# A change to a kernel

A Trainium2 kernel in raw Bass. Each change is traced through the code before it is run; then its result is given, and at the end why.

## The inputs

From the reference program:

~~~python
kernel_name = 'mk_gnn_resnorm_d1_gnn_r64_b60282'
_drawn_inputs = setup_inputs
def setup_inputs(seed: int=0):
    np.random.seed(seed)
    _w = jnp.asarray
    def _rec_inputs():
        import jax
        import jax.numpy as jnp
        _gk = jax.random.key(seed)
        x = -0.0002117 + 1 * jax.random.normal(jax.random.fold_in(_gk, 1), (100000, 256), jnp.float32)
        src = jax.random.randint(jax.random.fold_in(_gk, 2), (25000,), 0, 100000, jnp.int32)
        dst = jax.random.randint(jax.random.fold_in(_gk, 3), (25000,), 0, 100000, jnp.int32)
        _o = jnp.argsort(dst, stable=True)
        src = src[_o]
        dst = dst[_o]
        edge_weight = jax.random.uniform(jax.random.fold_in(_gk, 12), (25000,), jnp.float32, 0.0, 0.03125)
        return (x, src, dst, edge_weight)
    x, src, dst, edge_weight = _rec_inputs()
    def _L0_gnn_setup():
        import jax, jax.numpy as jnp
        import numpy as np
        N_NODES = 100000
        N_EDGES = 50000
        D_IN = 256
        N_BLOCKS = 4
        D_OUT = 256
        def _spmm(edge_src, edge_dst, edge_weight, feats, n_nodes):
            msgs = edge_weight[:, None] * feats[edge_src]
            return jax.ops.segment_sum(msgs, edge_dst, num_segments=n_nodes)
        key = jax.random.key(seed)
        ks = jax.random.split(key, 6)
        x = jax.random.normal(ks[0], (N_NODES, D_IN), dtype=jnp.float32)
        edge_src = jax.random.randint(ks[1], (N_EDGES,), 0, N_NODES, dtype=jnp.int32)
        edge_dst = jax.random.randint(ks[2], (N_EDGES,), 0, N_NODES, dtype=jnp.int32)
        edge_weight = jax.random.uniform(ks[3], (N_EDGES,), dtype=jnp.float32) / 32.0
        stdv_w = 1.0 / np.sqrt(D_OUT)
        shared_weight = jax.random.uniform(ks[4], (D_IN * N_BLOCKS, D_OUT), minval=-stdv_w, maxval=stdv_w, dtype=jnp.float32)
        stdv_b = 1.0 / np.sqrt(D_OUT)
        output_bias = jax.random.uniform(ks[5], (D_OUT,), minval=-stdv_b, maxval=stdv_b, dtype=jnp.float32)
        return {'x': x, 'edge_src': edge_src, 'edge_dst': edge_dst, 'edge_weight': edge_weight, 'shared_weight': shared_weight, 'output_bias': output_bias}
    _L0_gnn_all = _L0_gnn_setup()
    _L0_gnn_in = {k: v for k, v in _L0_gnn_all.items() if k in ('shared_weight', 'output_bias')}
    del _L0_gnn_all
    return {'x': x, 'src': src, 'dst': dst, 'edge_weight': edge_weight, 'L0_gnn_shared_weight': _L0_gnn_in['shared_weight'], 'L0_gnn_output_bias': _L0_gnn_in['output_bias']}
def setup_inputs(seed=0):
    import zlib
    import numpy as np
    out = dict(_drawn_inputs(seed))
    spreads = {}
    factors = {'edge_weight': 25.137}
    for name, (base, spread) in spreads.items():
        noise = np.random.default_rng([zlib.crc32(name.encode()), seed]).standard_normal(out[name].shape)
        drawn = base * np.exp(spread * noise) if base else spread * noise
        out[name] = jnp.asarray(drawn.astype(out[name].dtype))
    for name, factor in factors.items():
        out[name] = (out[name] * factor).astype(out[name].dtype)
    return out
~~~

## The kernel

This version passes the check below. Parts that the changes do not touch are left out, as marked.

~~~python
def gnn_program(nc, x, src, dst, edge_weight, weight, bias, out):
    import concourse.bass as bass
    from concourse import mybir
    from contextlib import ExitStack
    f32, i32 = mybir.dt.float32, mybir.dt.int32
    ALU = mybir.AluOpType
    ACT = mybir.ActivationFunctionType
    N, D = x.shape
    E = src.shape[0]
    P = 128
    KC = D // P
    BLOCKS = weight.shape[0] // D
    EPS = 1e-5
    RPP = 4
    UROWS = P * RPP
    UNITS = N // UROWS
    TAIL_ROWS = N - UNITS * UROWS
    TAIL_RPP = 2
    TAIL_P = TAIL_ROWS // TAIL_RPP
    assert TAIL_P * TAIL_RPP == TAIL_ROWS and TAIL_P % 16 == 0
    RING = 3
    BODIES = UNITS // RING
    assert BODIES * RING == UNITS
    EPT = P - 1
    G = 4
    TILES = -(-E // EPT)
    TILES += -TILES % (2 * G)
    GROUPS = TILES // G
    FULL = E // EPT
    REST = E - FULL * EPT
    SLOTS = 2 * P
    assert 0 < REST < EPT and P < FULL < SLOTS - 1 and TILES <= SLOTS
    A_START = 3
    A_END = A_START + GROUPS
    B_START = A_END + 2
    B_GROUPS = BODIES - B_START
    TABLE_OPS = 8
    STEPS = TILES // TABLE_OPS
    LISTED = A_START + STEPS
    assert STEPS * TABLE_OPS == TILES and LISTED + STEPS == A_END
    HALF = TABLE_OPS // 2
    MATCHED = TABLE_OPS // G
    MATCHES = G + 1
    KEYED = FULL + 1
    ABSENT = 1 << 23
    CROWS = TILES * P
    CB = 2 * G
    C_BODIES_MAX = TILES // CB
    C_BODIES_MIN = B_GROUPS * G // CB + 1
    assert B_GROUPS * G % CB == 0
    FIELDS = 4
    v_dram = nc.dram_tensor("v_rows", (CROWS, D), f32).ap()
    list_dram = nc.dram_tensor("packed_edges", (TILES * P, FIELDS), f32).ap()
    c2_list_dram = nc.dram_tensor("c2_list_rows", (CROWS, D), f32).ap()
    keys_out2_dram = nc.dram_tensor("keys_out2", (SLOTS * P,), f32).ap()
    c_dram = [nc.dram_tensor(f"c{n}_rows", (CROWS, D), f32).ap() for n in (1, 2)]
    tail_keys_dram = nc.dram_tensor("tail_keys", (SLOTS, P), f32).ap()
    keys_out_dram = nc.dram_tensor("keys_out", (SLOTS * P,), f32).ap()
    ctx = ExitStack()
    with ctx:
        def sb(name, shape, dt=f32):
            return ctx.enter_context(nc.sbuf_tensor(name, shape, dt))
        def pb(name):
            return ctx.enter_context(nc.psum_tensor(name, [P, 2 * D], f32))
        def sem(name):
            return ctx.enter_context(nc.semaphore(name))
        def sems(name, n):
            return [sem(f"{name}{k}") for k in range(n)]
# ... lines 69 to 86 left out
        ROWS = 2 * G
# ... lines 88 to 104 left out
        tail_node = sb("tail_node", [P, SLOTS], i32)
# ... lines 106 to 131 left out
        tailx_idx = [sb(f"tailx_idx{k}", [P, G], i32) for k in range(2)]
        tailo_idx = [sb(f"tailo_idx{k}", [P, G], i32) for k in range(2)]
# ... lines 134 to 155 left out
        tail_x = [x_ring[0][:, k * D:(k + 1) * D] for k in range(G)]
# ... lines 157 to 159 left out
        co = [o_ring[0][:, k * D:(k + 1) * D] for k in range(G)]
# ... lines 161 to 241 left out
        tailo_staged = sem("tailo_staged")
        tailx_in = sems("tailx_in", G)
# ... lines 244 to 255 left out
        scattered = sems("scattered", G)
        ctx.enter_context(nc.allow_non_contiguous_dma(reason="a few hundred single keys and four-byte table entries"))
        block = ctx.enter_context(nc.Block())
        def until(eng, s, value):
            if not isinstance(value, int) or value > 0:
                eng.wait_ge(s, value)
        def body_count(eng):
            eng.wait_ge(bodies_ready, 1)
            return eng.value_load(more_bodies[0:1, 0:1], min_val=0, max_val=C_BODIES_MAX - C_BODIES_MIN) + C_BODIES_MIN
        def phase_c_tiles(n_bodies):
            return TILES + CB * n_bodies
        PAIRS = 2 * UNITS + 1
        def unit_rows(ap, u):
            return ap[bass.ds(u * UROWS, UROWS), :].rearrange("(p r) d -> p (r d)", r=RPP)
        tail_rows = [ap[UNITS * UROWS:N, :].rearrange("(p r) d -> p (r d)", r=TAIL_RPP) for ap in (x, out)]
        @block.sync
        def _(sp):
            def as_column(ap):
                return ap.rearrange("(t o) -> t o", o=1)
# ... lines 275 to 281 left out
            for table, ap in ((dst_i, dst), (src_i, src), (w_l, edge_weight)):
# ... lines 283 to 285 left out
                sp.dma_start(table[FULL - P:FULL - P + 1, 1, 1:1 + REST],
                             ap[FULL * EPT:E].rearrange("(o c) -> o c", o=1)).then_inc(edges_loaded, 16)
            whole = dst[0:FULL * EPT].rearrange("(t c) -> t c", c=EPT)
            sp.dma_start(dst_i[1:P, 0, 0:1], whole[0:P - 1, EPT - 1:EPT]).then_inc(edges_loaded, 16)
            sp.dma_start(dst_i[0:FULL - P + 1, 1, 0:1], whole[P - 1:FULL, EPT - 1:EPT]).then_inc(edges_loaded, 16)
            sp.dma_start(next_i[:, 0, 0:EPT], whole[0:P, :]).then_inc(edges_loaded, 16)
            sp.dma_start(next_i[0:FULL - P, 1, 0:EPT], whole[P:FULL, :]).then_inc(edges_loaded, 16)
            sp.dma_start(next_i[FULL - P:FULL - P + 1, 1, 0:REST],
                         dst[FULL * EPT:E].rearrange("(o c) -> o c", o=1)).then_inc(edges_loaded, 16)
            sp.dma_start(next_i[:, 0, EPT:P], whole[1:P + 1, 0:1]).then_inc(edges_loaded, 16)
            sp.dma_start(next_i[0:FULL - P - 1, 1, EPT:P], whole[P + 1:FULL, 0:1]).then_inc(edges_loaded, 16)
            sp.dma_start(next_i[FULL - P - 1:FULL - P, 1, EPT:P],
                         as_column(dst[FULL * EPT:FULL * EPT + 1])).then_inc(edges_loaded, 16)
            sp.dma_start(list_dram.rearrange("(p c) f -> p (c f)", p=P), list_blank).then_inc(table_blank, 16)
            def load_unit(u, k):
                sp.wait_ge(xT_psum, 2 * u + 2)
                sp.dma_start(x_ring[k][:, :], unit_rows(x, u + RING)).then_inc(x_loaded[k], 16)
            def store_unit(u, k):
                sp.wait_ge(normed, u + 1)
                sp.dma_start(unit_rows(out, u), o_ring[k][:, :]).then_inc(stored[k], 16)
            def store_half(g, half, table=c_dram[0], before=0):
                sp.wait_ge(sum_copied, G * g + G * before + 2 * half + 2)
                sp.dma_start(table[bass.ds(g * (G * P) + 2 * half * P, 2 * P), :].rearrange("(k p) d -> p k d", p=P),
                             sums[0][:, 2 * half:2 * half + 2, :]).then_inc(halves_stored[half], 16)
            def blank_v(g):
                sp.dma_start(v_dram[bass.ds(g * (G * P), G * P), :].rearrange("(p r) d -> p (r d)", r=G),
                             bias4[:, :]).then_inc(v_blank, 16)
                sp.dma_start(c_dram[1][bass.ds(g * (G * P), G * P), :].rearrange("(p r) d -> p (r d)", r=G),
                             zeros).then_inc(c2_blank, 16)
            def load_keys(g):
                until(sp, keys_loaded, 16 * g)
                sp.dma_start(keys_out[:, bass.ds(g * (G * P), G * P)],
                             keys_out_dram[bass.ds(g * (G * P), G * P)].partition_broadcast(P)).then_inc(keys_loaded, 16)
            def dense_unit(i, k):
                u = RING * i + k
                load_unit(u, k)
                if not isinstance(u, int) or u >= RING:
                    store_unit(u - RING, k)
# ... lines 324 to 336 left out
            def body_a(i, last):
                g = i - A_START
                for k in range(RING):
                    dense_unit(i, k)
                    if k == 0 and not last:
                        load_keys(g + 1)
                    if k == 1:
                        blank_v(g)
                        store_half(g, 0)
                store_half(g, 1)
# ... lines 347 to 350 left out
            def load_keys2(g):
                until(sp, keys2_loaded, 16 * g)
                sp.dma_start(keys_out[:, bass.ds(g * (G * P), G * P)],
                             keys_out2_dram[bass.ds(g * (G * P), G * P)].partition_broadcast(P)).then_inc(keys2_loaded, 16)
# ... lines 355 to 357 left out
            sp.wait_ge(packed_blank, 1)
            rows = list_dram[0:TILES * EPT, :].rearrange("(t c) f -> t c f", c=EPT)
            sp.dma_start(packed[:, 0, 1:P, :], rows[0:P, :, :]).then_inc(packed_loaded, 16)
            sp.dma_start(packed[0:TILES - P, 1, 1:P, :], rows[P:TILES, :, :]).then_inc(packed_loaded, 16)
            sp.dma_start(packed[1:P, 0, 0, 0:1], rows[0:P - 1, EPT - 1, 0:1]).then_inc(packed_loaded, 16)
            sp.dma_start(packed[0:TILES - P, 1, 0, 0:1], rows[P - 1:TILES - 1, EPT - 1, 0:1]).then_inc(packed_loaded, 16)
            sp.dma_start(packed_next[:, 0:1], rows[1:P + 1, 0, 0:1]).then_inc(packed_loaded, 16)
            sp.dma_start(packed_next[0:TILES - P - 1, 1:2], rows[P + 1:TILES, 0, 0:1]).then_inc(packed_loaded, 16)
# ... lines 366 to 375 left out
            def body_b(i, last):
                g = i - B_START
                for k in range(RING):
                    u = RING * i + k
                    if not last:
                        load_unit(u, k)
                    elif k == 0:
# ... lines 383 to 387 left out
                    if k == 1:
                        store_half(g, 0, c2_list_dram, GROUPS)
                store_half(g, 1, c2_list_dram, GROUPS)
            with sp.Fori(B_START, BODIES - 1) as i:
                body_b(i, False)
            body_b(BODIES - 1, True)
            for u in range(UNITS - RING, UNITS):
                store_unit(u, u % RING)
            sp.wait_ge(normed, UNITS + 1)
            sp.dma_start(tail_rows[1], o_ring[0][0:TAIL_P, 0:TAIL_RPP * D]).then_inc(stored[0], 16)
            n_bodies = body_count(sp)
            with sp.Fori(B_GROUPS, 2 * n_bodies - 1) as g:
                load_keys2(g + 1)
                for half in range(2):
                    store_half(g, half, c2_list_dram, GROUPS)
            for half in range(2):
                store_half(2 * n_bodies - 1, half, c2_list_dram, GROUPS)
            for half in range(2):
                sp.wait_ge(halves_stored[half], n_bodies * 32 + 16 * GROUPS)
            def body_c(j):
                for k in range(CB):
                    n = CB * j + k
                    until(sp, t_psum, n - G + 1)
                    sp.dma_start(own_c2[k % G], c2_list_dram[bass.ds(n * P, P), :]).then_inc(own_loaded[k % G], 16)
            body_c(0)
            with sp.Fori(1, n_bodies) as j:
                body_c(j)
            for k in range(G):
                sp.wait_ge(v_scattered[k], n_bodies * (16 * CB // G))
            def body_d(j):
                for k in range(CB):
                    n = CB * j + k
                    until(sp, ta_psum, n - G + 1)
                    sp.dma_start(c1_in[k % G], c_dram[0][bass.ds(n * P, P), :]).then_inc(c1_loaded[k % G], 16)
                    until(sp, cy_copied, n - G + 1)
                    sp.dma_start(v_in[k % G], v_dram[bass.ds(n * P, P), :]).then_inc(v_loaded[k % G], 16)
            body_d(0)
            with sp.Fori(1, TILES // CB) as j:
                body_d(j)
            for k in range(RING):
                sp.wait_ge(stored[k], 16 * (BODIES + (k == 0)))
            for k in range(G):
                sp.wait_ge(scattered[k], 16 * GROUPS)
        @block.gpsimd
        def _(pool):
            pool.memset(ident[:, :], 0.0).then_inc(consts, 1)
            pool.wait_ge(consts, 1)
            pool.affine_select(out=ident[:, :], in_=ident[:, :], compare_op=ALU.not_equal, fill=1.0,
                               base=0, pattern=[[-1, P]], channel_multiplier=1).then_inc(identity_ready, 1)
            pool.iota(place_number, [[1, P]], base=0, channel_multiplier=0,
                      allow_small_or_imprecise_dtypes=True).then_inc(numbers_ready, 1)
            pool.iota(row_r[:, :, :], [[P * P, 2], [1, P]], base=0, channel_multiplier=P,
                      allow_small_or_imprecise_dtypes=True).then_inc(numbers_ready, 1)
            pool.iota(body_starts[:, :], [[CB * EPT, C_BODIES_MAX]], base=0, channel_multiplier=0,
                      allow_small_or_imprecise_dtypes=True).then_inc(numbers_ready, 1)
            pool.memset(ones[:, :], 1.0).then_inc(consts, 1)
            pool.memset(below[:, :], 1.0).then_inc(consts, 1)
            pool.memset(below_tile[:, :, :], 1.0).then_inc(consts, 1)
            pool.wait_ge(consts, 4)
            pool.affine_select(out=below[:, :], in_=below[:, :], compare_op=ALU.is_gt, fill=0.0,
                               base=0, pattern=[[1, P]], channel_multiplier=-1).then_inc(numbers_ready, 1)
            pool.affine_select(out=below_tile[:, :, :], in_=below_tile[:, :, :], compare_op=ALU.is_gt, fill=0.0,
                               base=0, pattern=[[-P, 2], [1, SLOTS]], channel_multiplier=-1).then_inc(numbers_ready, 1)
            nought = pool.alloc_register("nought")
            bound = pool.alloc_register("bound")
            pool.reg_mov(nought, 0)
            def limit(rows):
                pool.reg_add(bound, nought, rows - 1)
            def gather(dest, table, rows, index, s):
                pool.indirect_dma_start(dest, None, table, bass.IndirectOffsetOnAxis(ap=index, axis=0),
                                        bounds_check=bound, oob_is_err=False).then_inc(s, 16)
            def scatter(table, source, index, s):
                pool.indirect_dma_start(table, bass.IndirectOffsetOnAxis(ap=index, axis=0), source, None,
                                        bounds_check=bound, oob_is_err=False).then_inc(s, 16)
            def gather_a(g, k):
                pool.wait_ge(gather_staged, G * g + k + 1)
                limit(N)
                if not isinstance(g, int) or g > 0:
                    pool.wait_ge(summed, G * g - G + k + 1)
                    limit(N)
                gather(rows_in[k][:, :], x[:, :], N, gather_idx[0][:, k:k + 1], gathered[k])
            def gather_b(g, k):
                pool.wait_ge(gather_staged, G * g + (TILES + k + 1))
                limit(CROWS)
                pool.wait_ge(summed, G * g + (TILES - G + k + 1))
                limit(CROWS)
                gather(rows_in[k][:, :], c_dram[0][:, :], CROWS, gather_idx[0][:, k:k + 1], gathered[k])
            def scatter_c2(g, k):
                pool.wait_ge(c2_idx_staged, G * g + k + 1)
                limit(CROWS)
                pool.wait_ge(sum_copied, G * g + (TILES + k + 1))
                limit(CROWS)
                scatter(c_dram[1][:, :], sums[0][:, k, :], tailo_idx[0][:, k:k + 1], c2_scattered[k])
            def group_b(g, last=False):
                for k in range(G):
                    if not last:
                        gather_b(g + 1, k)
                    if k:
                        scatter_c2(g, k - 1)
                scatter_c2(g, G - 1)
# ... lines 488 to 501 left out
            def body_a(i, step):
                for k in range(G):
                    table_ops(i, step, range(MATCHED * k, MATCHED * k + MATCHED))
                    if step != "pack, last":
                        gather_a(i - A_START + 1, k)
# ... lines 507 to 512 left out
            with pool.Fori(A_START + 1, LISTED) as i:
                body_a(i, "look up")
            with pool.Fori(LISTED, A_END - 1) as i:
                body_a(i, "pack")
            body_a(A_END - 1, "pack, last")
            for half in range(2):
                pool.wait_ge(halves_stored[half], 16 * GROUPS)
                limit(CROWS)
            pool.wait_ge(c2_blank, 16 * GROUPS)
            limit(CROWS)
            for k in range(G):
                gather_b(0, k)
            group_b(0)
            with pool.Fori(1, B_GROUPS) as g:
                group_b(g)
            n_bodies = body_count(pool)
            with pool.Fori(B_GROUPS, 2 * n_bodies - 1) as g:
                group_b(g)
            group_b(2 * n_bodies - 1, True)
            for half in range(2):
                pool.wait_ge(halves_stored[half], n_bodies * 32 + 16 * GROUPS)
            for k in range(G):
                pool.wait_ge(c2_scattered[k], n_bodies * 32)
            pool.wait_ge(v_blank, 16 * GROUPS)
            pool.wait_ge(normed, UNITS + 1)
            for k in range(RING):
                pool.wait_ge(stored[k], 16 * (BODIES + (k == 0)))
            C_TILES = phase_c_tiles(n_bodies)
            LAG = 6
            def scatter_v(n, group, late):
                pool.wait_ge(v_copied, n + 1)
                limit(CROWS)
                pool.wait_ge(v_staged, group + 1)
                limit(CROWS)
                scatter(v_dram[:, :], v_out[late % G], tailo_idx[late // G][:, late % G:late % G + 1],
                        v_scattered[late % G])
            def body_c(j):
                for k in range(CB):
                    n = CB * j + k
                    if k % G == 0:
                        pool.wait_ge(gather_staged, C_TILES + (G + k // G + 1) + 2 * j)
                        limit(CROWS)
                    pool.wait_ge(summed, C_TILES + (k - ROWS + 1) + CB * j)
                    limit(CROWS)
                    gather(rows_in[k][:, :], c_dram[1][:, :], CROWS, gather_idx[k // G][:, k % G:k % G + 1],
                           gathered[k])
                    if not isinstance(j, int) or k >= LAG:
                        scatter_v(n - LAG, 2 * j + (k - LAG) // G, (k - LAG) % CB)
            body_c(0)
            with pool.Fori(1, n_bodies) as j:
                body_c(j)
            for k in range(CB - LAG, CB):
                scatter_v(CB * n_bodies - CB + k, 2 * n_bodies - 2 + k // G, k)
            def scatter_out(n, group, late):
                pool.wait_ge(cnormed, n + 1)
                limit(N)
                pool.wait_ge(tailo_staged, group + 1)
                limit(N)
                scatter(out[:, :], co[late % G], tailo_idx[late // G][:, late % G:late % G + 1], scattered[late % G])
            def body_d(j):
                for k in range(CB):
                    n = CB * j + k
                    if k % G == 0:
                        pool.wait_ge(tailx_staged, 2 * j + k // G + 1)
                        limit(N)
                    until(pool, ta_psum, n - G + 1)
                    limit(N)
                    gather(tail_x[k % G], x[:, :], N, tailx_idx[k // G][:, k % G:k % G + 1], tailx_in[k % G])
                    if not isinstance(j, int) or k >= LAG:
                        scatter_out(n - LAG, 2 * j + (k - LAG) // G, (k - LAG) % CB)
            body_d(0)
            with pool.Fori(1, TILES // CB) as j:
                body_d(j)
            for n in range(TILES - LAG, TILES):
                scatter_out(n, n // G, n % CB)
        @block.scalar
        def _(act):
            def copy_xT(p, k, rows=P):
                act.wait_ge(xT_psum, p + 1)
                until(act, y_psum, p - 1)
                view = [t[:, :].rearrange("p (q c) -> p q c", c=P)[:, :, 0:rows] for t in (xT[k % 2], ps_xT[k % 2])]
                act.copy(view[0], view[1]).then_inc(xT_copied, 1)
            def roots(u, slot, rows=P, tiles=RPP):
                act.wait_ge(var_ready, u + 1)
                act.activation(std[slot][0:rows, 0:tiles], mean_var[slot][0:rows, 0:tiles, 1], ACT.Sqrt,
                               bias=eps[0:rows, :]).then_inc(std_ready, 1)
            def normalise(u, slot, turn, half, rows=P):
                if half == 0:
                    act.wait_ge(shift_ready, u + 1)
                    until(act, stored[slot], 16 * turn)
                for r in (2 * half, 2 * half + 1):
                    last = act.activation(o_ring[slot][0:rows, r * D:(r + 1) * D], y_ring[slot][0:rows, r * D:(r + 1) * D],
                                          ACT.Identity, bias=shift[slot][0:rows, r:r + 1],
                                          scale=rstd[slot][0:rows, r:r + 1])
                if half == 1 or rows < P:
                    last.then_inc(normed, 1)
            def await_sum(e, carried):
                if carried:
                    act.wait_ge(carry_ready, e + 2)
                else:
                    act.wait_ge(summed, e + 1)
            def copy_sum(e, k, uses, carried, scatters=None):
                await_sum(e, carried)
                if k % 2 == 0:
                    until(act, halves_stored[k // 2], 16 * uses)
                if scatters is not None:
                    until(act, c2_scattered[k], 16 * scatters)
                act.copy(sums[0][:, k, :], ps_sum[k % 2][:, 0:D]).then_inc(sum_copied, 1)
            def pair(i, k):
                copy_xT(2 * RING * i + k, k % 2)
                unit_steps(i, k)
            def unit_steps(i, k):
                u, slot, half = RING * i + k // 2, k // 2, k % 2
                if half == 0 and (not isinstance(u, int) or u >= 3):
                    normalise(u - 3, slot, i - 1, 1)
                if half == 1 and (not isinstance(u, int) or u >= 1):
                    roots(u - 1, (slot - 1) % RING)
                if half == 1 and (not isinstance(u, int) or u >= 2):
                    normalise(u - 2, (slot - 2) % RING, i - (slot < 2), 0)
            def count_tiles(step, ks):
                for k in ks:
                    last = act.activation(sign_out[k], first_keys, ACT.Sign, scale=-1.0,
                                          bias=source_key[:, bass.ds(TABLE_OPS * step + k, 1)],
                                          accum_out=signs[:, bass.ds(TABLE_OPS * step + k, 1)])
                if ks[-1] == TABLE_OPS - 1:
                    last.then_inc(signs_ready, 1)
# ... lines 639 to 664 left out
            body_a(B_START, False, True)
            with act.Fori(B_START + 1, BODIES) as i:
                body_a(i, False, True)
            copy_xT(2 * UNITS, 0, TAIL_P)
# ... lines 669 to 676 left out
            n_bodies = body_count(act)
            with act.Fori(B_GROUPS, 2 * n_bodies) as g:
                for k in range(G):
                    copy_sum(TILES + G * g + k, k, g + GROUPS, k < G - 1, g)
            for half in range(2):
                act.wait_ge(halves_stored[half], n_bodies * 32 + 16 * GROUPS)
            for k in range(G):
                act.wait_ge(c2_scattered[k], n_bodies * 32)
            C_TILES = phase_c_tiles(n_bodies)
            def body_c(j):
                for k in range(CB):
                    n = CB * j + k
                    await_sum(C_TILES + n, k < CB - 1)
                    until(act, t_psum, n - G + 1)
                    act.copy(sums[0][:, k % G, :], ps_sum[k % 2][:, 0:D]).then_inc(sum_copied, 1)
                    act.wait_ge(t_psum, n + 1)
                    until(act, v_psum, n - 1)
                    act.copy(xT[k % 2][:, :], ps_xT[k % 2][:, :]).then_inc(t_copied, 1)
            body_c(0)
            with act.Fori(1, n_bodies) as j:
                body_c(j)
            act.wait_ge(normed, UNITS + 1)
            act.wait_ge(v_psum, n_bodies * CB)
            def c_roots(n, k):
                act.wait_ge(cvar_ready, n + 1)
                act.activation(cstd[k % G][:, :], cmv[k % G][:, 1:2], ACT.Sqrt, bias=eps[:, :]).then_inc(cstd_ready, 1)
            def c_normalise(n, k, turn):
                act.wait_ge(cshift_ready, n + 1)
                until(act, scattered[k % G], 16 * turn)
                act.activation(co[k % G], cy[k % G], ACT.Identity, bias=cshift[k % G][:, :],
                               scale=crstd[k % G][:, :]).then_inc(cnormed, 1)
            def d_tile(n, j, k):
                act.wait_ge(ta_psum, n + 1)
                until(act, cy_psum, n - 1)
                act.copy(xT[k % 2][:, :], ps_xT[k % 2][:, :]).then_inc(ta_copied, 1)
                if not isinstance(n, int) or n >= 2:
                    c_roots(n - 2, (k - 2) % G)
                if not isinstance(n, int) or n >= 3:
                    c_normalise(n - 3, (k - 3) % G, j - (k < 3))
            for n in range(2 * G):
                d_tile(n, n // G, n % G)
            with act.Fori(2, GROUPS) as j:
                for k in range(G):
                    d_tile(G * j + k, j, k)
            c_roots(TILES - 2, (TILES - 2) % G)
            c_normalise(TILES - 3, (TILES - 3) % G, GROUPS - 1)
            c_roots(TILES - 1, (TILES - 1) % G)
            c_normalise(TILES - 2, (TILES - 2) % G, GROUPS - 1)
            c_normalise(TILES - 1, (TILES - 1) % G, GROUPS - 1)
        @block.tensor
        def _(pe):
            pe.wait_ge(identity_ready, 1)
            pe.wait_ge(w0_ready, KC)
            def turn_pair(p, k, i, rows=P):
                slot, half = k // 2, k % 2
                if half == 0:
                    pe.wait_ge(x_loaded[slot], 16 * i + 16)
                until(pe, xT_copied, p - 1)
                for r in range(2):
                    for c in range(KC):
                        at = (2 * half + r) * D + c * P
                        q = r * KC + c
                        last = pe.transpose(ps_xT[half][:, q * P:q * P + rows], x_ring[slot][0:rows, at:at + P],
                                            ident[0:rows, 0:rows])
                return last.then_inc(xT_psum, 1)
            def multiply_part(p, half, q, rows=P):
                if q == 0:
                    pe.wait_ge(xT_copied, p + 1)
                    until(pe, y_copied, p - 1)
                r, c = q // KC, q % KC
                last = pe.matmul(ps_y[half][0:rows, r * D:(r + 1) * D], xT[half][:, q * P:q * P + rows],
                                 w_sb[:, c, :], start=c == 0, stop=c == KC - 1)
                if q == 2 * KC - 1:
                    last.then_inc(y_psum, 1)
            def multiply_pair(p, half, rows=P):
                for q in range(2 * KC):
                    multiply_part(p, half, q, rows)
            def sum_tile(e, k, row):
                pe.wait_ge(sel_ready, e + 1)
                pe.wait_ge(carry_ready, e + 1)
                until(pe, sum_copied, e - 1)
                pe.matmul(ps_sum[k % 2][:, 0:D], sel[k % G][:, :], rows_in[row][:, :],
                          start=True, stop=True).then_inc(summed, 1)
            def body_a(i, tiles, b=False):
                for k in range(2 * RING):
                    p = 2 * RING * i + k
                    turn_pair(p, k, i)
                    if not isinstance(p, int) or p >= 1:
                        multiply_pair(p - 1, (k - 1) % 2)
                    if tiles and k >= 2:
                        e = TILES + G * (i - B_START) if b else G * (i - A_START)
                        sum_tile(e + (k - 2), k - 2, k - 2)
            def turn_lists(lists, done):
                for q, rows in enumerate(lists):
                    for h in range(2):
                        at = (2 * (q % 2) + h) * P
                        last = pe.transpose(ps_list[q // 2][:, at:at + P], rows[h], ident[:, :])
                last.then_inc(done, 1)
# ... lines 775 to 797 left out
            last.then_inc(based, 1)
            with pe.Fori(LISTED, A_END) as i:
                body_a(i, True)
            body_a(A_END, False)
# ... lines 802 to 804 left out
            body_a(A_END + 1, False)
            with pe.Fori(B_START, BODIES) as i:
                body_a(i, True, True)
            turn_pair(2 * UNITS, 0, BODIES, TAIL_P)
            multiply_pair(2 * UNITS - 1, 1)
            multiply_pair(2 * UNITS, 0, rows=TAIL_P)
            n_bodies = body_count(pe)
            with pe.Fori(B_GROUPS, 2 * n_bodies) as g:
                for k in range(G):
                    sum_tile(TILES + G * g + k, k, k)
            C_TILES = phase_c_tiles(n_bodies)
            pe.wait_ge(xT_copied, PAIRS)
            pe.wait_ge(y_copied, PAIRS)
            def turn_rows(banks, rows, done):
                for r, part in enumerate(rows):
                    for c in range(KC):
                        q = r * KC + c
                        last = pe.transpose(banks[:, q * P:(q + 1) * P], part[:, c * P:(c + 1) * P], ident[:, :])
                last.then_inc(done, 1)
            def multiply(k, first, done):
                for q in range(2 * KC):
                    last = pe.matmul(ps_y[k % 2][:, 0:D], xT[k % 2][:, q * P:(q + 1) * P], w_sb[:, first + q, :],
                                     start=q == 0, stop=q == 2 * KC - 1)
                last.then_inc(done, 1)
            def multiply_v(n, k):
                pe.wait_ge(t_copied, n + 1)
                until(pe, v_copied, n - 1)
                multiply(k, 2 * KC, v_psum)
            def body_c(j):
                for k in range(CB):
                    n = CB * j + k
                    sum_tile(C_TILES + n, k, k)
                    if not isinstance(n, int) or n > 0:
                        multiply_v(n - 1, k - 1)
                    pe.wait_ge(own_loaded[k % G], 32 * j + 16 * (k // G) + 16)
                    pe.wait_ge(sum_copied, C_TILES + n + 1)
                    until(pe, t_copied, n - 1)
                    turn_rows(ps_xT[k % 2], (own_c2[k % G], sums[0][:, k % G, :]), t_psum)
            body_c(0)
            with pe.Fori(1, n_bodies) as j:
                body_c(j)
            multiply_v(CB * n_bodies - 1, CB - 1)
            pe.wait_ge(t_copied, CB * n_bodies)
            pe.wait_ge(v_copied, CB * n_bodies)
            def multiply_d(n, k):
                pe.wait_ge(ta_copied, n + 1)
                until(pe, cy_copied, n - 1)
                multiply(k, 0, cy_psum)
            def body_d(j):
                for k in range(G):
                    n = G * j + k
                    pe.wait_ge(tailx_in[k], 16 * j + 16)
                    pe.wait_ge(c1_loaded[k], 16 * j + 16)
                    until(pe, ta_copied, n - 1)
                    turn_rows(ps_xT[k % 2], (tail_x[k], c1_in[k]), ta_psum)
                    if not isinstance(n, int) or n > 0:
                        multiply_d(n - 1, k - 1)
            body_d(0)
            with pe.Fori(1, GROUPS) as j:
                body_d(j)
            multiply_d(TILES - 1, TILES - 1)
        @block.vector
        def _(dve):
            dve.memset(dst_i[:, :, :], -1).then_inc(blank, 1)
            dve.memset(next_i[:, :, :], -1).then_inc(blank, 1)
            dve.memset(src_i[:, :, :], ABSENT).then_inc(blank, 1)
            blank_fields = list_blank.rearrange("p (c f) -> p c f", f=FIELDS)
            for f, value in enumerate((-1.0, 0.0, float(ABSENT), float(ABSENT))):
                last = dve.memset(blank_fields[:, :, f], value)
            last.then_inc(blank, 1)
            dve.memset(w_l[:, :, 1:P], 0.0)
            dve.memset(w_l[:, :, 0:1], 1.0).then_inc(blank, 1)
            dve.memset(src_tail[:, :], ABSENT)
            for k in range(G):
                dve.memset(rows_in[k][:, :], 0.0)
            dve.memset(eps[:, :], EPS).then_inc(blank, 1)
            dve.wait_ge(weights_loaded, 16 * (1 + RPP))
            dve.wait_ge(identity_ready, 1)
            for c in range(KC):
                dve.tensor_tensor(w_sb[:, c, c * P:(c + 1) * P], w_sb[:, c, c * P:(c + 1) * P], ident[:, :],
                                  ALU.add).then_inc(w0_ready, 1)
            def columns(dest, table, t, n):
                return dve.tensor_scalar(dest, table[:, bass.ds(t, n)], 0, None, ALU.add)
            def copy_y(p, u, slot, half, rows=P):
                dve.wait_ge(y_psum, p + 1)
                until(dve, normed, u - RING + 1)
                dve.tensor_tensor(y_ring[slot][0:rows, half * 2 * D:(half + 1) * 2 * D], ps_y[half][0:rows, :],
                                  bias2[0:rows, :], ALU.add).then_inc(y_copied, 1)
            def unit_stats(p, slot, half, rows=P):
                dve.wait_ge(y_copied, p + 1)
                for r in (2 * half, 2 * half + 1):
                    last = dve.bn_stats(stats[slot][0:rows, r, :], y_ring[slot][0:rows, r * D:(r + 1) * D])
                last.then_inc(stats_ready, 1)
            def unit_inverse(u, slot, rows=P, tiles=RPP):
                dve.wait_ge(std_ready, u + 1)
                dve.reciprocal(rstd[slot][0:rows, 0:tiles], std[slot][0:rows, 0:tiles]).then_inc(rstd_ready, 1)
            def unit_variance(slot, rows=P, tiles=RPP):
                for r in range(tiles):
                    last = dve.bn_aggr(mean_var[slot][0:rows, r, :], stats[slot][0:rows, r, :])
                last.then_inc(var_ready, 1)
            def unit_shift(u, slot, rows=P, tiles=RPP):
                dve.wait_ge(rstd_ready, u + 1)
                dve.scalar_tensor_tensor(out=shift[slot][0:rows, 0:tiles], in0=mean_var[slot][0:rows, 0:tiles, 0],
                                         scalar=-1.0, in1=rstd[slot][0:rows, 0:tiles], op0=ALU.mult,
                                         op1=ALU.mult).then_inc(shift_ready, 1)
            def unit_end(u, k):
                dve.wait_ge(stats_ready, 2 * u + 2)
                if not isinstance(u, int) or u >= 1:
                    unit_inverse(u - 1, (k - 1) % RING)
                unit_variance(k)
                if not isinstance(u, int) or u >= 1:
                    unit_shift(u - 1, (k - 1) % RING)
            def select(e, k, t, weights, keys=key_in):
                until(dve, summed, e - G + 1)
                dve.tensor_scalar(sel[k % G][:, :], keys_out[:, bass.ds(t * P, P)], keys[:, bass.ds(t, 1)],
                                  weights[:, bass.ds(t, 1)], ALU.is_equal, ALU.mult).then_inc(sel_ready, 1)
            def carry_of(e, gathers, k, before):
                dve.wait_ge(gathered[k], 16 * gathers + 16)
                if before is None:
                    dve.memset(rows_in[k][0:1, :], 0.0).then_inc(carry_ready, 1)
                elif before == "psum":
                    dve.wait_ge(summed, e)
                    dve.tensor_copy(rows_in[k][0:1, :], ps_sum[(k - 1) % 2][0:1, 0:D]).then_inc(carry_ready, 1)
                else:
                    dve.wait_ge(sum_copied, e)
                    dve.tensor_copy(rows_in[k][0:1, :], sums[0][0:1, G - 1, :]).then_inc(carry_ready, 1)
            def stage_table(i, step, half):
# ... lines 932 to 939 left out
                else:
                    t = TABLE_OPS * (i - STEPS) + HALF * half
                    for f, table in enumerate((key_in, w1, src_tail, own)):
                        columns(record[:, to, f], table, t, HALF)
                    columns(table_idx[:, to], place, t, HALF).then_inc(table_staged, 1)
            def match_tails(step, part):
                for k in range(MATCHED * part, MATCHED * part + MATCHED):
                    last = dve.scalar_tensor_tensor(out=match_out[k], in0=tails_found[:, k, :],
                                                    scalar=source_key[:, bass.ds(TABLE_OPS * step + k, 1)],
                                                    in1=place_number, op0=ALU.is_equal, op1=ALU.mult,
                                                    accum_out=place_found[:, k:k + 1])
                last.then_inc(matched, 1)
# ... lines 952 to 961 left out
            def copy_pair(i, k):
                copy_y(2 * RING * i + k, RING * i + k // 2, k // 2, k % 2)
            def measure_pair(i, k):
                u, slot, half = RING * i + k // 2, k // 2, k % 2
                unit_stats(2 * RING * i + k, slot, half)
                if half:
                    unit_end(u, slot)
            def dense_body(i, pairs=range(2 * RING)):
                for k in pairs:
                    copy_pair(i, k)
                    measure_pair(i, k)
            def next_index(g, k, last, b=False):
                if not last:
                    columns(gather_idx[0][:, k:k + 1], src_tail2 if b else src_node, G * g + G + k,
                            1).then_inc(gather_staged, 1)
                if b:
                    until(dve, c2_scattered[k], 16 * g)
                    columns(tailo_idx[0][:, k:k + 1], own2, G * g + k, 1).then_inc(c2_idx_staged, 1)
            def body_a(i, step, last=False, before_last_pair=None, b=False):
                g = i - B_START if b else i - A_START
# ... lines 982 to 985 left out
                found = step == "look up" and not (isinstance(g, int) and g == 0)
                dve.wait_ge(keys2_loaded if b else keys_loaded, 16 * g + 16)
                select(e, 0, t, weights, keys)
                copy_pair(i, 0)
# ... lines 990 to 1036 left out
            def after(instruction, s, count):
                count[0] += 1
                instruction.then_inc(s, 1)
                dve.wait_ge(s, count[0])
# ... lines 1041 to 1050 left out
            dve.memset(later[:, :], float(ABSENT)).then_inc(tables_ready, 1)
            columns(gather_idx[0][:, :], src_node, 0, G).then_inc(gather_staged, G)
            dense_body(0, range(2 * RING - 1, 2 * RING))
            dense_body(1, range(2 * RING - 1))
# ... lines 1055 to 1127 left out
            dve.wait_ge(packed_tables, 1)
            columns(gather_idx[0][:, :], src_tail2, 0, G).then_inc(gather_staged, G)
            dense_body(A_END + 1, range(2, 2 * RING))
            body_a(B_START, None, b=True)
# ... lines 1132 to 1154 left out
            C_TILES = phase_c_tiles(n_bodies)
# ... lines 1156 to 1160 left out
            def stage_c(g, half):
                columns(gather_idx[half][:, :], src_tail2, G * g, G).then_inc(gather_staged, 1)
            def copy_v(n, k, turn):
                dve.wait_ge(v_psum, n + 1)
                until(dve, v_scattered[k % G], 16 * turn)
                dve.tensor_tensor(v_out[k % G], ps_y[k % 2][:, 0:D], bias4[:, 0:D], ALU.add).then_inc(v_copied, 1)
            def body_c(j):
                select(C_TILES + CB * j, 0, CB * j, w_packed, key_in2)
                carry_of(C_TILES + CB * j, 2 * n_bodies + GROUPS + j, 0, None if isinstance(j, int) and j == 0 else "sums")
                select(C_TILES + CB * j + 1, 1, CB * j + 1, w_packed, key_in2)
                for k in range(CB):
                    n, g = CB * j + k, 2 * j + k // G
                    if k % G == 0:
                        stage_c(g + 1, (k // G + 1) % 2)
                    if k + 1 < CB:
                        carry_of(C_TILES + n + 1, 2 * n_bodies + GROUPS + j if k + 1 < G else j, k + 1, "psum")
                    if k + 2 < CB:
                        select(C_TILES + n + 2, k + 2, n + 2, w_packed, key_in2)
                    if k % G == 1:
                        for q in range(G):
                            until(dve, v_scattered[q], 16 * (g - 1))
                        columns(tailo_idx[k // G][:, :], own2, G * g, G).then_inc(v_staged, 1)
                    if not isinstance(n, int) or n > 0:
                        copy_v(n - 1, k - 1, g - (k % G == 0))
            stage_c(0, 0)
            body_c(0)
            body_c(1)
            with dve.Fori(2, n_bodies) as j:
                body_c(j)
            copy_v(CB * n_bodies - 1, CB - 1, 2 * n_bodies - 1)
            for q in range(G):
                dve.wait_ge(v_scattered[q], n_bodies * (16 * CB // G))
            def stage_d(g, half):
                columns(tailx_idx[half][:, :], tail_node, G * g, G).then_inc(tailx_staged, 1)
            def c_copy(n, k, use):
                dve.wait_ge(cy_psum, n + 1)
                dve.wait_ge(v_loaded[k % G], 16 * use)
                until(dve, cnormed, n - G + 1)
                dve.tensor_tensor(cy[k % G], ps_y[k % 2][:, 0:D], v_in[k % G], ALU.add).then_inc(cy_copied, 1)
                dve.wait_ge(cy_copied, n + 1)
                dve.bn_stats(cstats[k % G][:, :], cy[k % G]).then_inc(cstats_ready, 1)
            def c_inverse(n, k):
                dve.wait_ge(cstd_ready, n + 1)
                dve.reciprocal(crstd[k % G][:, :], cstd[k % G][:, :]).then_inc(crstd_ready, 1)
            def c_variance(k):
                dve.bn_aggr(cmv[k % G][:, :], cstats[k % G][:, :]).then_inc(cvar_ready, 1)
            def c_shift(n, k):
                dve.wait_ge(crstd_ready, n + 1)
                dve.scalar_tensor_tensor(out=cshift[k % G][:, :], in0=cmv[k % G][:, 0:1], scalar=-1.0,
                                         in1=crstd[k % G][:, :], op0=ALU.mult, op1=ALU.mult).then_inc(cshift_ready, 1)
            def c_finish(n, k, use):
                if not isinstance(n, int) or n >= 1:
                    c_copy(n - 1, k - 1, use)
                    dve.wait_ge(cstats_ready, n)
                    if not isinstance(n, int) or n >= 2:
                        c_inverse(n - 2, k - 2)
                    c_variance(k - 1)
                    if not isinstance(n, int) or n >= 2:
                        c_shift(n - 2, k - 2)
            def body_d(j):
                for k in range(CB):
                    n, g = CB * j + k, 2 * j + k // G
                    if k % G == 0:
                        for q in range(G):
                            until(dve, tailx_in[q], 16 * g)
                        stage_d(g + 1, (k // G + 1) % 2)
                    if k % G == 1:
                        for q in range(G):
                            until(dve, scattered[q], 16 * (g - 1))
                        columns(tailo_idx[k // G][:, :], tail_node, G * g, G).then_inc(tailo_staged, 1)
                    c_finish(n, k, g + (k % G > 0))
            stage_d(0, 0)
            body_d(0)
            with dve.Fori(1, TILES // CB) as j:
                body_d(j)
            c_finish(TILES, TILES, GROUPS)
            c_inverse(TILES - 1, TILES - 1)
            c_shift(TILES - 1, TILES - 1)
_INS = ["x", "src", "dst", "edge_weight", "L0_gnn_shared_weight", "L0_gnn_output_bias"]
def kernel(**inputs):
    import numpy as _np
    import concourse.bacc as _bacc
    from concourse import mybir as _mybir
    from concourse.bass_utils import run_bass_kernel_spmd as _run
    nc = _bacc.Bacc("TRN2", target_bir_lowering=False, num_devices=1)
    arrays, args = {}, []
    for name in _INS:
        a = _np.ascontiguousarray(inputs[name])
        arrays[f"in_{name}"] = a
        args.append(nc.dram_tensor(f"in_{name}", a.shape, _mybir.dt.from_np(a.dtype), kind="ExternalInput").ap())
    out = nc.dram_tensor("out_rows", inputs["x"].shape, _mybir.dt.float32, kind="ExternalOutput").ap()
    gnn_program(nc, *args, out)
    r = _run(nc, [arrays], core_ids=[0])
    return r.results[0]["out_rows"]
~~~

## The check

Each version is built for the chip and then run in the instruction-level simulator with its race detector on. The run must end, and the outputs must be finite and agree with the reference within bounds. A version can fail by a data race, a semaphore race, a deadlock, NaN or inf, wrong values, a read of memory that it has not written, or a refusal by the build. The simulator fills memory that was never written with NaN and refuses most reads of bytes that still belong to an earlier tile. The race detector takes semaphore waits and drains, with what follows from them, as order. Queue order serves between TensorE's matmuls and transposes, except in the row-tile case below; on another engine it does not order a compute instruction's write after an earlier compute instruction's read, whatever the distance. It also counts as data races, when nothing orders them, two engines on one PSUM bank and 32-partition quadrant, reads included; two matmuls from different row tiles of one tiling mode into one bank and quadrant; and two Pool instructions in which different Q7 cores both read or both write the same 16 partitions, the cores being counted from each operand's start partition. A wait on an engine's compute instruction covers its earlier compute instructions. Most reads of SBUF or PSUM bytes last written under another tensor's name are refused, padding included.

## Change 1, to the kernel above

~~~diff
--- before.py
+++ after.py
@@ -26,6 +26,9 @@
     TILES = -(-E // EPT)
     TILES += -TILES % (2 * G)
     GROUPS = TILES // G
+    REAL = -(-E // EPT)
+    REAL_BODIES = REAL // (2 * G)
+    LAST_P = 16 * (-(-(E - (REAL - 1) * EPT + 1) // 16))
     FULL = E // EPT
     REST = E - FULL * EPT
     SLOTS = 2 * P
@@ -414,20 +417,21 @@
                 body_c(j)
             for k in range(G):
                 sp.wait_ge(v_scattered[k], n_bodies * (16 * CB // G))
-            def body_d(j):
-                for k in range(CB):
+            def body_d(j, tiles=CB):
+                for k in range(tiles):
                     n = CB * j + k
                     until(sp, ta_psum, n - G + 1)
                     sp.dma_start(c1_in[k % G], c_dram[0][bass.ds(n * P, P), :]).then_inc(c1_loaded[k % G], 16)
                     until(sp, cy_copied, n - G + 1)
                     sp.dma_start(v_in[k % G], v_dram[bass.ds(n * P, P), :]).then_inc(v_loaded[k % G], 16)
             body_d(0)
-            with sp.Fori(1, TILES // CB) as j:
+            with sp.Fori(1, REAL_BODIES) as j:
                 body_d(j)
+            body_d(REAL_BODIES, REAL - CB * REAL_BODIES)
             for k in range(RING):
                 sp.wait_ge(stored[k], 16 * (BODIES + (k == 0)))
             for k in range(G):
-                sp.wait_ge(scattered[k], 16 * GROUPS)
+                sp.wait_ge(scattered[k], 16 * (REAL // G + (k < REAL % G)))
         @block.gpsimd
         def _(pool):
             pool.memset(ident[:, :], 0.0).then_inc(consts, 1)
@@ -568,22 +572,27 @@
                 limit(N)
                 pool.wait_ge(tailo_staged, group + 1)
                 limit(N)
-                scatter(out[:, :], co[late % G], tailo_idx[late // G][:, late % G:late % G + 1], scattered[late % G])
-            def body_d(j):
-                for k in range(CB):
+                rows = LAST_P if isinstance(n, int) and n == REAL - 1 else P
+                scatter(out[:, :], co[late % G][0:rows, :], tailo_idx[late // G][0:rows, late % G:late % G + 1],
+                        scattered[late % G])
+            def body_d(j, tiles=CB):
+                for k in range(tiles):
                     n = CB * j + k
                     if k % G == 0:
                         pool.wait_ge(tailx_staged, 2 * j + k // G + 1)
                         limit(N)
                     until(pool, ta_psum, n - G + 1)
                     limit(N)
-                    gather(tail_x[k % G], x[:, :], N, tailx_idx[k // G][:, k % G:k % G + 1], tailx_in[k % G])
+                    rows = LAST_P if isinstance(n, int) and n == REAL - 1 else P
+                    gather(tail_x[k % G][0:rows, :], x[:, :], N, tailx_idx[k // G][0:rows, k % G:k % G + 1],
+                           tailx_in[k % G])
                     if not isinstance(j, int) or k >= LAG:
                         scatter_out(n - LAG, 2 * j + (k - LAG) // G, (k - LAG) % CB)
             body_d(0)
-            with pool.Fori(1, TILES // CB) as j:
+            with pool.Fori(1, REAL_BODIES) as j:
                 body_d(j)
-            for n in range(TILES - LAG, TILES):
+            body_d(REAL_BODIES, REAL - CB * REAL_BODIES)
+            for n in range(REAL - LAG, REAL):
                 scatter_out(n, n // G, n % CB)
         @block.scalar
         def _(act):
@@ -715,14 +724,16 @@
                     c_normalise(n - 3, (k - 3) % G, j - (k < 3))
             for n in range(2 * G):
                 d_tile(n, n // G, n % G)
-            with act.Fori(2, GROUPS) as j:
+            with act.Fori(2, REAL // G) as j:
                 for k in range(G):
                     d_tile(G * j + k, j, k)
-            c_roots(TILES - 2, (TILES - 2) % G)
-            c_normalise(TILES - 3, (TILES - 3) % G, GROUPS - 1)
-            c_roots(TILES - 1, (TILES - 1) % G)
-            c_normalise(TILES - 2, (TILES - 2) % G, GROUPS - 1)
-            c_normalise(TILES - 1, (TILES - 1) % G, GROUPS - 1)
+            for n in range(REAL - REAL % G, REAL):
+                d_tile(n, n // G, n % G)
+            c_roots(REAL - 2, (REAL - 2) % G)
+            c_normalise(REAL - 3, (REAL - 3) % G, (REAL - 3) // G)
+            c_roots(REAL - 1, (REAL - 1) % G)
+            c_normalise(REAL - 2, (REAL - 2) % G, (REAL - 2) // G)
+            c_normalise(REAL - 1, (REAL - 1) % G, (REAL - 1) // G)
         @block.tensor
         def _(pe):
             pe.wait_ge(identity_ready, 1)
@@ -850,8 +861,8 @@
                 pe.wait_ge(ta_copied, n + 1)
                 until(pe, cy_copied, n - 1)
                 multiply(k, 0, cy_psum)
-            def body_d(j):
-                for k in range(G):
+            def body_d(j, tiles=G):
+                for k in range(tiles):
                     n = G * j + k
                     pe.wait_ge(tailx_in[k], 16 * j + 16)
                     pe.wait_ge(c1_loaded[k], 16 * j + 16)
@@ -860,9 +871,10 @@
                     if not isinstance(n, int) or n > 0:
                         multiply_d(n - 1, k - 1)
             body_d(0)
-            with pe.Fori(1, GROUPS) as j:
+            with pe.Fori(1, REAL // G) as j:
                 body_d(j)
-            multiply_d(TILES - 1, TILES - 1)
+            body_d(REAL // G, REAL % G)
+            multiply_d(REAL - 1, REAL - 1)
         @block.vector
         def _(dve):
             dve.memset(dst_i[:, :, :], -1).then_inc(blank, 1)
@@ -1217,8 +1229,8 @@
                     c_variance(k - 1)
                     if not isinstance(n, int) or n >= 2:
                         c_shift(n - 2, k - 2)
-            def body_d(j):
-                for k in range(CB):
+            def body_d(j, tiles=CB):
+                for k in range(tiles):
                     n, g = CB * j + k, 2 * j + k // G
                     if k % G == 0:
                         for q in range(G):
@@ -1231,11 +1243,12 @@
                     c_finish(n, k, g + (k % G > 0))
             stage_d(0, 0)
             body_d(0)
-            with dve.Fori(1, TILES // CB) as j:
+            with dve.Fori(1, REAL_BODIES) as j:
                 body_d(j)
-            c_finish(TILES, TILES, GROUPS)
-            c_inverse(TILES - 1, TILES - 1)
-            c_shift(TILES - 1, TILES - 1)
+            body_d(REAL_BODIES, REAL - CB * REAL_BODIES)
+            c_finish(REAL, REAL, (REAL - 1) // G + 1)
+            c_inverse(REAL - 1, REAL - 1)
+            c_shift(REAL - 1, REAL - 1)
 _INS = ["x", "src", "dst", "edge_weight", "L0_gnn_shared_weight", "L0_gnn_output_bias"]
 def kernel(**inputs):
     import numpy as _np
~~~

### Trace

1. Hunks in order.
- Constants: REAL, REAL_BODIES, LAST_P added.
- SP body_d: `tiles` argument, shorter loop, partial body, new final waits on `scattered[k]`.
- Pool: scatter_out and the tail_x gather use `rows` partitions on the last tile; shorter loop, partial body, drain over REAL-LAG..REAL-1. Touches co, tail_x, tailo_idx, tailx_idx, scattered, tailx_in.
- ACT: loop to REAL//G, extra d_tile, closing c_roots/c_normalise; cnormed, cstd_ready, scattered.
- PE: partial body_d, final multiply_d; ta_psum, cy_psum, ps_xT, ps_y.
- DVE: partial body_d, closing c_finish/c_inverse/c_shift; tailx_staged, tailo_staged, v_loaded.

2. Numbers. E=25000, EPT=127, 127·196=24892, so FULL=196, REST=108, REAL=197, TILES=200, GROUPS=50, CB=8, REAL_BODIES=24, partial body 197-192=5 tiles (192..196). REAL//G=49, REAL%G=1. LAST_P=16·ceil((108+1)/16)=112. Tiles 0..196 give slot 0 fifty uses (0,4,..,196) and slots 1..3 forty-nine each.

3. SP. body_d(24,5): n=196 waits ta_psum>=193 and cy_copied>=193, both reachable, since each reaches 197. c1_loaded[0] and v_loaded[0] end at 800, the others at 784. Final waits: scattered[0]>=800, the others >=784, equal to the use counts of step 2.

4. Pool gathers. body_d(24,5) has int j=24. k=0 waits tailx_staged>=49, k=4 waits >=50. DVE stages group 0 first, then g+1 at each k%G==0; at j=24, k=0 it stages group 49 (count 50), at k=4 group 50 (count 51). The waits are met. Group 50 reads tail_node columns 200..203 of SLOTS=256, in bounds; the earlier code also reached g+1=50, at j=24, k=4, so no new columns are read.

5. Pool scatters. The guard is `if not isinstance(j, int) or k >= LAG`, written so that body_d(0) skips negative tiles. Which tiles are scattered now?
- body_d(0): k=6,7 scatter tiles 0,1.
- Fori j=1..23: every k scatters n-6; j=1 gives 2..9, j=23 gives 178..185.
- body_d(24,5): j is the Python int 24, so `not isinstance(j, int)` is false; k runs 0..4, all below LAG=6. Nothing is scattered.
- `for n in range(REAL - LAG, REAL)`: tiles 191..196.
Tiles 186..190 are never scattered. Their slots: 186→2, 187→3, 188→0, 189→1, 190→2. Every slot loses an increment of 16, slot 2 loses two.

6. Value of each scattered[] before the drain: tiles up to 185. Slot 0: 0..184, 47 uses, 752. Slot 1: 1..185, 47, 752. Slot 2: 2..182, 46, 736. Slot 3: 3..183, 46, 736.

7. Who waits for more? ACT c_normalise(n,k,turn) has `until(act, scattered[k % G], 16 * turn)`, turn = n//4. Tiles 186, 187: turn 46, 736, met. Tiles 188, 189: turn 47 on slots 0, 1, 752, met. Tile 190: slot 2, turn 47, needs 752; slot 2 holds 736. The next scatter on slot 2 is tile 194, whose `pool.wait_ge(cnormed, n + 1)` needs 195, and even the first drain scatter, tile 191, needs cnormed>=192. ACT stops at cnormed=190, inside d_tile(193), after its copy and c_roots(191). Pool waits on ACT and ACT on Pool.

8. DVE has the same dependence. At j=24, k=1, g=48: `until(dve, scattered[q], 16 * (g - 1))` needs 752 on all four slots; slots 2 and 3 hold 736, since tiles 186 and 187 were skipped. DVE stops there, before staging tailo group 48 and before c_finish(193). cy_copied is then 192 (c_finish(192) copied tile 191). PE multiply_d(194) would need cy_copied>=193, and ACT's d_tile(194) is never reached anyway. No engine can raise scattered[2] or scattered[3].

9. Does a race come before the stall? co[2] is written for tile 186 after scattered[2]>=736, which covers the read by tile 182. Tiles 186..189 are written into co slots and never read, and no second write occurs, as tile 190 blocks. tailo_idx[1] was written for group 47 at j=23, k=5 after scattered>=736 on all slots; slots 2, 3 reach 736 with tiles 182, 183, which need only tailo_staged 46. Values of 736 on slots 0, 1 come from tiles 180, 181; the later increments from 184, 185 wait on tailo_staged>=47 and cnormed, as in the unchanged loop. All of this is ordinary steady-state order, so nothing unordered appears first.

10. Pool gathers up to the stall. Tile 196 waits ta_psum>=193, met when PE turns tile 192 (tailx_in[0]>=784, c1_loaded[0]>=784, ta_copied>=191). It writes tail_x[0] rows 0..111 after PE has read tile 192; tailx_idx[1] was staged with group 49 behind tailx_staged>=50. The operand starts at partition 0 and has 112 partitions, an SBUF destination with an int32 index column of matching height. Rows 112..127 keep tile 192's data under the name x_ring0, written memory. Whether the builder takes an indirect DMA with 112 indices is not printed; the Trainium skill does not say.

11. DVE staging of tailx: at j=24, k=0, `until(dve, tailx_in[q], 16 * g)` needs 768, reached by tile 191's group. At k=4 it would need 784, reachable, but DVE never arrives.

12. PE and ACT tails, briefly. PE body_d(49,1) waits tailx_in[0]>=800 and c1_loaded[0]>=800, matching fifty uses; multiply_d(196,196) uses bank 0, as turn_rows(ps_xT[0]). ACT turns for 194, 195, 196 are 48, 48, 49, correct had all scatters been issued. DVE c_finish(197,197,50) waits v_loaded[0]>=800, matching SP. These counts are consistent, and the waits on them are not reached.

13. The tables behind tail_node are filled in lines left out; whether row 112 onward of tile 196 holds only absent indices is not judged and does not decide the outcome.

14. Weighing. The missing five scatters are certain on every schedule: the guard is evaluated at build time on an int j. scattered[2] and scattered[3] stay at 736 while DVE and ACT wait for 752, and Pool's next scatter waits for cnormed>=192, which ACT cannot give. No race precedes it by step 9, and wrong rows in `out` would only show if the run ended. A build refusal of the 112-row indirect DMA is possible but unsupported by any printed line. The forecast is a deadlock near the end of phase D.

Verdict before the run: it deadlocks (chance of passing: 2 in 100).

### Result

The version deadlocked.

~~~text
DeadlockException: Deadlock detected!
simulate(): machine quiescent with 6 timeline(s) still parked — deadlock:
  Core 0: PL waits for ACT, ACT waits for PL.
  The program has branches, so an instruction said to be still to come may never run.
  Core 0: PL is stuck at I-1729 (EventSemaphore, just before kernel.py:464): cnormed (Sem216) is 190 and must be >= 192. ACT I-2783 (Activation, kernel.py:715) adds 1 on each pass of its loop, and ACT is stuck in that loop at I-2793; 7 more instructions would add to it.
  Core 0: ACT is stuck at I-2793 (Activation, kernel.py:715): scattered2 (Sem219) is 736 and must be >= 752. PL I-1746 (DMACopy, kernel.py:464) would add 16, but comes 11 instructions after I-1729, where PL is stuck.
  Core 0: PE is stuck at I-4230 (EventSemaphore, just before kernel.py:837): ta_copied (Sem208) is 194 and must be >= 195. ACT I-2772 (TensorCopy, kernel.py:720) adds 1 on each pass of its loop, and ACT is stuck in that loop at I-2793; 4 more instructions would add to it.
  Core 0: SP is stuck at I-797 (DMACopy, kernel.py:426): cy_copied (Sem210) is 192 and must be >= 193. DVE I-6906 (TensorTensor, kernel.py:1211) would add 1, but comes 3 instructions after I-6901, where DVE is stuck; 4 more instructions would add to it.
  Core 0: DVE is stuck at I-6901 (EventSemaphore, just before kernel.py:899): scattered2 (Sem219) is 736 and must be >= 752. PL I-1746 (DMACopy, kernel.py:464) would add 16, but comes 11 instructions after I-1729, where PL is stuck.
~~~

## Trying a fix

Steps 5 to 8 found it: the guard on `j` skips tiles 186..190, leaving `scattered2` at 736 below 752 and `cnormed` at 190 below 192. The guard must test `n`. The same cut also drops `tailo_staged` 50, staged only at `k == 5`, which tile 196 awaits.

~~~diff
--- before.py
+++ after.py
@@ -587,5 +587,5 @@
                     gather(tail_x[k % G][0:rows, :], x[:, :], N, tailx_idx[k // G][0:rows, k % G:k % G + 1],
                            tailx_in[k % G])
-                    if not isinstance(j, int) or k >= LAG:
+                    if not isinstance(n, int) or n >= LAG:
                         scatter_out(n - LAG, 2 * j + (k - LAG) // G, (k - LAG) % CB)
             body_d(0)
@@ -1247,4 +1247,7 @@
                 body_d(j)
             body_d(REAL_BODIES, REAL - CB * REAL_BODIES)
+            for q in range(G):
+                dve.wait_ge(scattered[q], 16 * (REAL // G - 1))
+            columns(tailo_idx[REAL // G % 2][:, :], tail_node, REAL - REAL % G, G).then_inc(tailo_staged, 1)
             c_finish(REAL, REAL, (REAL - 1) // G + 1)
             c_inverse(REAL - 1, REAL - 1)
~~~

The partial body now scatters tiles 186..190 with groups 46 and 47, and the drain does 191..196. DVE stages group 49 after `scattered` reaches 768 on all slots, the place it had before `c_finish(197)`; tile 191 can be scattered by then, since its `c_shift` ran in `c_finish(193)`. Final counts are 800 and 784. What remains open is the 112-row indirect DMA and the left-out code that fills `tail_node`. Chance of passing: 88 in 100.

The patched version passed the check.

The run bears out both hunks together: every wait in the last body is now met and the outputs agree. It tested neither hunk alone and nothing ran on a chip. The patch cures the fault and keeps the whole change; the wait for 768 is the one the `k % G == 1` step would have made at g = 49. That staging serves only `REAL % G == 1`: with another remainder the body stages the group itself.

## Why change 1 failed

By the code, a guard decided at build time must be right, in every call, for what it protects, the tile number: `n - LAG` is negative only in `body_d(0)`. Before the change that was the one call with an integer `j`, so testing `j` gave the same answer.

Likewise every group scattered needs its staging. Full bodies always ran k = 5; the shortened one ends at 4.

A chip would hang too: the Trainium skill's "Debugging Trainium Hangs" lists unsatisfiable semaphore waits as a cause.

The trace in hindsight. Steps 5 to 8 decided it, and the waits at which they stop Pool, ACT and DVE are the ones in the message. Step 12 is true for the counts it lists but incomplete: it left out `tailo_staged`, which with the guard alone mended would reach only 49 while `scatter_out(196, 49, 4)` needs 50, a second deadlock that the patched version removes. Step 3 is false in "since each reaches 197": ta_psum stops at 196, as PE is stuck in multiply_d(194) after turning tile 195, and cy_copied stops at 192 and SP is stuck on that wait, so v_loaded[0] ends at 784, not at the 800 that step gives. Step 10's doubt about the 112-row indirect DMA is settled for the build, which accepted it; this says nothing of the chip. Step 13 concerned left-out lines and made no guess; the patched version's outputs agree with the reference on these inputs.

To carry over. When a loop body gains a peeled last call with a plain integer index, re-evaluate every build-time guard in it (`isinstance`, `k >= LAG`, `k % G == 1`) for that call, and count each semaphore's increments against the last wait on it.
